# A change to a kernel

A Trainium2 kernel in raw Bass. Each change is traced through the code before it is run; then its result is given, and at the end why.

## The inputs

From the reference program:

~~~python
kernel_name = 'mk_flamingo_gated_d1_seqx_r8_a998d9'
~~~

The reference program's inputs, by name, type and shape:

~~~text
x: float32 [4, 256, 256]
ctx_1024: float32 [4, 256, 128]
g_xattn: float32 [1]
g_ffn: float32 [1]
L0_xattn_in_proj_w: float32 [256, 128]
L0_xattn_conv_w: float32 [256, 4]
L0_xattn_conv_b: float32 [256]
L0_xattn_x_proj_w: float32 [40, 256]
L0_xattn_dt_proj_w: float32 [256, 8]
L0_xattn_dt_proj_b: float32 [256]
L0_xattn_A_log: float32 [256, 16]
L0_xattn_D: float32 [256]
L0_ffn_gate_w: float32 [256, 8]
L0_ffn_w0: float32 [8, 256, 512]
L0_ffn_w1: float32 [8, 256, 512]
L0_ffn_wo: float32 [8, 512, 256]
L0_ffn_decoder_segment_ids: int32 [4, 256]
L0_ffn_decoder_positions: int32 [4, 256]
~~~

## The kernel

This version passes the check below. Parts that the changes do not touch are left out, as marked.

~~~python
from contextlib import ExitStack
import numpy as np
import concourse.bass as bass
from concourse import mybir
F32 = mybir.dt.float32
F32R = mybir.dt.float32r
I32 = mybir.dt.int32
U32 = mybir.dt.uint32
ALU = mybir.AluOpType
ACT = mybir.ActivationFunctionType
AX_X = mybir.AxisListType.X
P = 128
B, L, DX = 4, 256, 256
DM, DI, DS, DC, DR = 128, 256, 16, 4, 8
E, MH, TOPK = 8, 512, 2
TOK = B * L
NBLK = TOK // P
NQ = 2
QB = B // NQ
QT = QB * L
QBLK = QT // P
# ... lines 22 to 25 left out
TURN_X_AT, X_OUT_AT, BASE_AT, BASE_OUT_AT = (17, 29), (22, 34), (23, 35), (28, 40)
ADD_X_AT, ADD_GZ_AT, X2_OUT_AT = ((41, 42), (56, 57)), (43, 44), 49
ROUTER_AT, LOGITS_AT, STATS_AT, RSTD_AT, ROOT_AT = 50, 53, (50, 51, 52), 55, 54
# ... lines 29 to 35 left out
COLS = SLOTS + SLOTS % 2
BC_HI, BC_LO = 32, 64
RING = 4
C_RING = 4
def build(nc, x, ctx_1024, g_xattn, g_ffn, in_proj_w, conv_w, conv_b, x_proj_w, dt_proj_w, dt_proj_b,
          A_log, D, gate_w, w0, w1, wo, out):
    stack = ExitStack()
    with stack:
        def sb(name, shape, dt=F32):
            return stack.enter_context(nc.sbuf_tensor(name, shape, dt))
        def sem(name):
            return stack.enter_context(nc.semaphore(name))
# ... lines 48 to 57 left out
        ctx_sb = early_part(NBLK * DM).rearrange("p (t d) -> p t d", t=NBLK)
        ctxT = early_part(B * (L + DC - 1)).rearrange("p (b l) -> p b l", b=B)
        tapw = early_part(2 * DC * DM).rearrange("p (h k d) -> p h k d", h=2, k=DC)
        tapwT = early_part(2 * DC * P).rearrange("p (h k e) -> p h k e", h=2, k=DC)
        sp_relu, sp_ln, sp_rest = ([early_part(QT) for h in range(2)] for _ in range(3))
# ... lines 63 to 65 left out
        inw = early_part(2 * DM).rearrange("p (h d) -> p h d", h=2)
# ... lines 67 to 71 left out
        xT = sb("xT", [P, 2, QT])
# ... lines 73 to 75 left out
        zs = in_WO(2).rearrange("p e k n -> p (e k n)").rearrange("p (t d) -> p t d", t=NBLK)
        C_rep = in_WO(3).rearrange("p e k n -> p (e k n)").rearrange("p (r t) -> p r t", r=C_RING)
        sel = sb("sel", [P, 2 * DS], F32R)
        at_dA = nc.sbuf_base
        dA = sb("dA", [P, 2, QT])
        at_states = nc.sbuf_base
        states = sb("states", [P, RING, QT])
        at_hC = nc.sbuf_base
        hC = sb("hC", [P, 2, QT])
        at_u = nc.sbuf_base
# ... lines 86 to 91 stand in the diff
        before = sb("before", [P, P])
        Aneg = sb("Aneg", [P, 2, DS])
        xprojT = sb("xprojT", [P, 2, BC_LO + 2 * DS])
# ... lines 95 to 103 stand in the diff
        mv = sb("mv", [P, 2, NBLK, 2])
        vare = sb("vare", [P, 2, NBLK])
        std = sb("std", [P, 2, NBLK])
        rstd = sb("rstd", [P, 2, NBLK])
        nmr = sb("nmr", [P, NBLK])
        gate_sb = sb("gate_sb", [P, 2, E])
        lg = sb("lg", [P, QT])
        xproj_sb = lg[0:DR + 2 * DS, 0:DX]
        diag_D = lg[:, DX:2 * DX].rearrange("p (h e) -> p h e", h=2)
        ended = lg[:, 0:SLOTS * E].rearrange("p (s e) -> p s e", e=E)
        gc, gc_gz = sb("gc", [P, 2, E]), sb("gc_gz", [P, 2, E])
        base = sb("base", [P, NBLK, E])
# ... lines 116 to 120 left out
        result_id = sb("result_id", [P, NQ, TOPK, QBLK])
# ... lines 122 to 154 left out
        sp_exp = [dA[:, h, :] for h in range(2)] + [tapwT[:, h, :, :].rearrange("p k e -> p (k e)") for h in range(2)]
        delta, du = ([t[:, q, h, :] for q in range(NQ) for h in range(2)] for t in (delta_sb, du_sb))
# ... lines 157 to 162 left out
        w_hi, w_lo = (overlay(name, [P, NQ * TOPK * QBLK], at_dA + (6 + i) * 512) for i, name in enumerate(("w_hi", "w_lo")))
        slot_id = overlay("slot_id", [P, NQ * TOPK * QBLK, COLS], at_hC + 2 * DX * 4)
        xT_hi_t = overlay("xT_hi", [P, 2, 2, P], at_states + QT * 4)
        xT_lo_t = overlay("xT_lo", [P, 2, 2, P], at_states)
        hidT_hi, hidT_lo = (overlay(n, [P, 4, P], at_states + b * QT * 4) for n, b in (("hidT_hi", 2), ("hidT_lo", 3)))
        WO_hi, WO_lo = (overlay(n, [P, 4, DX], at_u + b * 4 * DX * 4) for n, b in (("WO_hi", 0), ("WO_lo", 1)))
        xT_hi, xT_lo = ([t[:, i, :, :] for i in range(2)] for t in (xT_hi_t, xT_lo_t))
# ... lines 170 to 176 stand in the diff
        PZ = [stack.enter_context(nc.psum_tensor(f"PZ{i}", [P, 512], F32)) for i in range(2)]
# ... lines 178 to 185 stand in the diff
        XD = [bank[i][0:BC_LO + 2 * DS, :] for i in (4, 5)]
        DRAW = [bank[i] for i in (6, 7, 6, 7)]
        DEC, BCR = bank[0:2], bank[2:4]
# ... lines 189 to 195 stand in the diff
        tanh_ok, stats_ok, std_ok, rstd_ok, zs_ok = map(sem, ("tanh_ok", "stats_ok", "std_ok", "rstd_ok", "zs_ok"))
        inwT_ps_ok, inwT_ok, xi_ps = map(sem, ("inwT_ps_ok", "inwT_ok", "xi_ps"))
        taps_ok = [sem("taps_ok0"), sem("taps_ok1")]
        conv_ps, u_ok, xd_ps, dt_ok, bc_hi, bc_lo, draw_ps, abs_ok, relu_ok, sp_exp_ok, sp_ln_ok, one_plus, rest_ok, base_ok = map(
            sem, ("conv_ps", "u_ok", "xd_ps", "dt_ok", "bc_hi", "bc_lo", "draw_ps", "abs_ok", "relu_ok", "sp_exp_ok", "sp_ln_ok",
                  "one_plus", "rest_ok", "base_ok"))
        delta_ok, du_ok = sem("delta_ok"), sem("du_ok")
        dec_clear, b_ps, c_ps, c_ok = sem("dec_clear"), sem("b_ps"), sem("c_ps"), sem("c_ok")
        diag_ok, gz_ok, x2_ps, logits_ok = sem("diag_ok"), sem("gz_ok"), sem("x2_ps"), sem("logits_ok")
        exp_done, dbu_done, scan_done, hc_done, y_done = map(sem, ("exp_done", "dbu_done", "scan_done", "hc_done", "y_done"))
        row_f_ok = sem("row_f_ok")
        x_stored, row_hot_ok, slot_id_ok, table_ps, y_at_ok, x_at_ok = map(
            sem, ("x_stored", "row_hot_ok", "slot_id_ok", "table_ps", "y_at_ok", "x_at_ok"))
        x2_ok, stats2_ok, std2_ok, rstd2_ok, xn_ok, logit_ps = map(
            sem, ("x2_ok", "stats2_ok", "std2_ok", "rstd2_ok", "xn_ok", "logit_ps"))
        gc_ok, xT_turned, xT_kept, base_ps, base_kept = map(
            sem, ("gc_ok", "xT_turned", "xT_kept", "base_ps", "base_kept"))
        route, mask_ok, rank_ps, egap_ok, slots_ok = map(
            sem, ("route", "mask_ok", "rank_ps", "egap_ok", "slots_ok"))
# ... lines 215 to 221 stand in the diff
                  "y_ps", "y_sb"))
        y_out = [sem("y_out0"), sem("y_out1")]
        slot_hot_ok, wts_ok, slot_w_ok, w_at_ps, w_at_ok = map(sem, ("slot_hot_ok", "wts_ok", "slot_w_ok", "w_at_ps", "w_at_ok"))
        stored = sem("stored")
# ... lines 226 to 235 left out
        def rows_hot(eng, q):
            n = TOPK * QBLK
            rf = row_f[:, q, :, :].rearrange("p k t -> p (k t)").rearrange("p (n o) -> p n o", o=1).to_broadcast((P, n, P))
            ri = iota_row[:, :].rearrange("p (o r) -> p o r", o=1).to_broadcast((P, n, P))
            eng.wait_ge(row_f_ok, 1)
# ... lines 241 to 268 stand in the diff
            store_rows(0)
            sp.wait_ge(exp_done, NT)
            sp.wait_ge(dbu_done, NT)
            load_WO(0)
            load_WO(1)
            sp.wait_ge(hc_done, NT)
            load_WO(3)
            sp.wait_ge(x2_ps, NQ * QB)
# ... lines 277 to 281 left out
        def _(pool):
            pool.memset(ident[:, :], 0.0).then_inc(consts, 1)
            pool.wait_ge(consts, 1)
            pool.affine_select(out=ident[:, :], in_=ident[:, :], compare_op=ALU.not_equal, fill=1.0, base=0,
                               pattern=[[-1, P]], channel_multiplier=1).then_inc(consts, 1)
# ... lines 287 to 290 left out
            pool.memset(before[:, :], 1.0).then_inc(consts, 1)
            pool.memset(carry[:, :, :], 1.0).then_inc(consts, 1)
            pool.wait_ge(consts, 6)
            pool.affine_select(out=before[:, :], in_=before[:, :], compare_op=ALU.is_gt, fill=0.0, base=0,
                               pattern=[[1, P]], channel_multiplier=-1).then_inc(consts, 1)
            pool.memset(carry[:, :, 0:1], 0.0).then_inc(consts, 1)
            for tab, pattern in ((iota_e, [[0, QBLK], [1, E]]), (iota_c, [[0, 1], [1, COLS]]), (iota_k, [[0, E], [P, NBLK]]),
                                 (iota_s, [[1, SLOTS], [0, E]])):
                pool.iota(tab[:, :, :], pattern=pattern, base=0, channel_multiplier=0,
# ... lines 300 to 309 stand in the diff
                pool.tensor_tensor(sp_rest[c], sp_relu[c], sp_rest[c], ALU.subtract).then_inc(base_ok, 1)
            def lower(i):
                pool.wait_ge(W_hi_ok, i + 1)
                pool.tensor_tensor(lo_part(i), whole_part(i), hi_part(i), ALU.subtract).then_inc(W_lo_pool, 1)
            def times_C(at, end):
                for n in range(at, end):
                    pair = n // 2
                    pool.wait_ge(c_ok, pair + 1)
                    pool.wait_ge(scan_done, n + 1)
                    if n >= 2:
                        pool.wait_ge(y_done, n - 1)
# ... lines 321 to 328 stand in the diff
            softplus_base(3)
            times_C(11, NT)
            for i in range(len(SPLIT_AT), POOL_SPLITS):
                lower(i)
            pool.wait_ge(x_stored, 16 * NQ)
# ... lines 334 to 341 left out
            pool.wait_ge(stored, 16 * NQ)
            for s in range(SLOTS):
# ... lines 344 to 347 left out
                pool.wait_ge(y_sb, s + 1)
                pool.indirect_dma_start(out=out, out_offset=bass.IndirectOffsetOnAxis(ap=y_at[:, s:s + 1], axis=0),
# ... lines 350 to 370 stand in the diff
                act.wait_ge(rstd2_ok, 2 * (blocks[-1] // QBLK + 1))
                for i in blocks:
                    act.activation(xn[:, i, :], xs[:, i, :], ACT.Identity, bias=nmr[:, i:i + 1],
                                   scale=rstd[:, 1, i:i + 1]).then_inc(xn_ok, 1)
            def x2_out(q):
                for r in range(QB):
                    b = q * QB + r
                    act.wait_ge(x2_ps, b + 1)
                    act.activation(xs[:, 2 * b:2 * b + 2, :].rearrange("p t d -> p (t d)"), PZ[r][:, :], ACT.Copy).then_inc(x2_ok, 1)
            def x_out(q):
                for k in range(2):
# ... lines 382 to 384 left out
                    act.activation(xT[:, k, :], PZ[k][:, :], ACT.Copy).then_inc(xT_kept, 1)
            def base_out(q):
                act.wait_ge(base_ps, q + 1)
                act.activation(base[:, q * QBLK:(q + 1) * QBLK, :].rearrange("p t e -> p (t e)"), PZ[0][:, 0:QBLK * E], ACT.Copy).then_inc(base_kept, 1)
            def upper(i):
# ... lines 390 to 401 stand in the diff
            act.wait_ge(std_ok, 1)
# ... lines 403 to 423 stand in the diff
                act.activation(DRAW[c], sp_exp[c], ACT.Identity, bias=1.0).then_inc(one_plus, 1)
            def exponent(c):
                act.wait_ge(abs_ok, c + 1)
                act.activation(sp_exp[c], sp_exp[c], ACT.Exp, scale=-1.0).then_inc(sp_exp_ok, 1)
            def logarithm(c):
                act.wait_ge(sp_exp_ok, c + 1)
                if c >= 2:
# ... lines 431 to 437 stand in the diff
                for n in range(at, end):
                    q, pair, h = n // (2 * DS), n // 2, n % 2
# ... lines 440 to 452 left out
                    if h == 0:
# ... lines 454 to 456 left out
                        act.activation(C_rep[:, pair % C_RING, :], BCR[(pair + 1) % 2], ACT.Copy).then_inc(c_ok, 1)
                    act.wait_ge(delta_ok, 2 * q + h + 1)
                    if n >= 2:
                        act.wait_ge(scan_done, n - 1)
                    act.activation(DEC[n % 2].rearrange("p (b l) -> p b l", b=QB)[:, :, 1:L],
                                   delta[2 * q + h].rearrange("p (b l) -> p b l", b=QB)[:, :, 1:L],
                                   ACT.Exp, scale=Aneg[:, h, pair % DS:pair % DS + 1]).then_inc(exp_done, 1)
# ... lines 464 to 475 stand in the diff
            act.wait_ge(dec_clear, 2)
            decay(0, 2)
# ... lines 478 to 481 left out
            magnitude(2)
# ... lines 483 to 493 left out
            logarithm(3)
            decay(13, ROOT_AT)
            root(0)
            act.preload_act_table_set("natural_log_exp_and_others")
            decay(ROOT_AT, NORM_AT[0])
            normed((0, 1))
            decay(NORM_AT[0], NORM_AT[1])
# ... lines 501 to 506 stand in the diff
            act.wait_ge(c_ps, NT // 2)
            for i in range(len(SPLIT_AT), DVE_SPLITS[1]):
# ... lines 509 to 511 left out
            normed(range(QBLK, NBLK))
            act.wait_ge(gap_ok, 1)
            act.activation(egap[:, :], gap[:, :], ACT.Exp).then_inc(egap_ok, 1)
# ... lines 515 to 543 left out
            def y_out_of_bank(s, i, reused):
# ... lines 545 to 547 left out
                act.activation(y_tile[i], bank[7][:, i * DX:(i + 1) * DX], ACT.Copy,
                               scale=w_at[:, bass.ds(s, 1)]).then_inc(y_sb, 1)
# ... lines 550 to 569 left out
            for s in range(SLOTS - 3, SLOTS):
                expert_tile(s, s % 2, 16 * ((s - 1) // 2))
# ... lines 572 to 578 stand in the diff
            pe.wait_ge(ld["inw"], 16)
            for h in range(2):
# ... lines 581 to 625 stand in the diff
                    pe.wait_ge(c_ok, pair)
                pe.matmul(BCR[pair % 2], sel[:, pair % DS:pair % DS + 1].to_broadcast((P, P)), BC[:, pair // DS, :], start=True, stop=True).then_inc(b_ps, 1)
            def spread_C(pair):
                pe.wait_ge(bc_lo, pair // DS + 1)
                if pair:
                    pe.wait_ge(dbu_done, 2 * pair)
                pe.matmul(BCR[(pair + 1) % 2], sel[:, DS + pair % DS:DS + pair % DS + 1].to_broadcast((P, P)), BC[:, pair // DS, :], start=True, stop=True).then_inc(c_ps, 1)
            def sum_states(n):
                q, m, h = n // (2 * DS), n // 2 % DS, n % 2
# ... lines 635 to 640 stand in the diff
                pe.matmul(PY[:, h, :], ident[:, :], hC[:, n % 2, :], start=False, stop=(m == DS - 1)).then_inc(y_done, 1)
            def through(at, end):
                for n in range(at, end):
# ... lines 644 to 649 left out
            def turn_x(q):
                if q:
                    pe.wait_ge(base_kept, q)
                else:
# ... lines 654 to 660 stand in the diff
                pe.wait_ge(gc_ok, 1)
                for r in range(QBLK):
                    for k in range(2):
                        mm = pe.matmul(PZ[0][:, r * E:(r + 1) * E], xT[:, k, r * P:(r + 1) * P], gc[:, k, :], start=(k == 0), stop=(k == 1))
                mm.then_inc(base_ps, 1)
            def add_x(q, r):
# ... lines 667 to 670 left out
                    pe.wait_ge(base_kept, NQ)
                for l in range(2):
# ... lines 673 to 682 stand in the diff
                for h in range(2):
                    pe.wait_ge(gz_ok, 2 * q + h + 1)
                    if not q:
# ... lines 686 to 692 stand in the diff
                pe.wait_ge(mask_ok, 1)
                m = mask[:, :, :, :].rearrange("p q t e -> p (q t e)")
                pe.matmul(RANKS[:, 0:NBLK * E], before[:, :], m, start=True, stop=True)
# ... lines 696 to 705 stand in the diff
            turn_x(0)
            through(TURN_X_AT[0] + 1, BASE_AT[0] + 1)
# ... lines 708 to 712 left out
            at = BASE_AT[1] + 1
            for r in range(QB):
                through(at, ADD_X_AT[0][r] + 1)
                add_x(0, r)
                at = ADD_X_AT[0][r] + 1
            for r in range(QB):
                through(at, ADD_GZ_AT[r] + 1)
                add_gz(0, r)
                at = ADD_GZ_AT[r] + 1
            through(at, ROUTER_AT + 1)
            router(0)
            at = ROUTER_AT + 1
            for r in range(QB):
                through(at, ADD_X_AT[1][r] + 1)
                add_x(1, r)
                at = ADD_X_AT[1][r] + 1
# ... lines 729 to 744 left out
            for j in range(n):
                if j % (n // NQ) == 0:
                    pe.wait_ge(row_hot_ok, j // (n // NQ) + 1)
                mm = pe.matmul(TABLE[:, 0:COLS], row_hot[:, j, :], slot_id[:, j, :], start=(j == 0), stop=(j == n - 1))
# ... lines 749 to 786 left out
            def down(s, i):
# ... lines 788 to 791 left out
                for n, (x, w) in enumerate(((hidT_hi, WO_hi), (hidT_hi, WO_lo), (hidT_lo, WO_hi))):
# ... lines 793 to 796 left out
                    for k in range(4):
                        mm = pe.matmul(bank[7][:, i * DX:(i + 1) * DX], x[:, k, :], w[:, k, :],
# ... lines 799 to 827 left out
        @block.vector
        def _(dve):
# ... lines 830 to 841 stand in the diff
            dve.wait_ge(stats_ok, NBLK)
            for i in range(NBLK):
                dve.bn_aggr(mv[:, 0, i, :], stats[:, 0, i, :]).then_inc(stats_ok, 1)
            dve.wait_ge(stats_ok, 2 * NBLK)
            dve.tensor_scalar(vare[:, 0, :], mv[:, 0, :, 1], EPS, None, ALU.add).then_inc(stats_ok, 1)
            def tap(h, back):
# ... lines 848 to 896 stand in the diff
                    dve.tensor_scalar(sp_rest[c], sp_exp[c], 1.0, None, ALU.add).then_inc(one_plus, 1)
# ... lines 898 to 914 stand in the diff
                dve.wait_ge(du_ok, 2 * q + h + 1)
                if n >= RING:
                    dve.wait_ge(hc_done, n - RING + 1)
                dve.tensor_tensor(states[:, n % RING, :], BCR[pair % 2], du[2 * q + h], ALU.mult).then_inc(dbu_done, 1)
            def scan(n):
                dve.wait_ge(exp_done, n + 1)
                dve.wait_ge(dbu_done, n + 1)
                dve.tensor_tensor_scan(states[:, n % RING, :], DEC[n % 2], states[:, n % RING, :], 0.0,
                                       ALU.mult, ALU.add).then_inc(scan_done, 1)
            def through(at, end):
                for n in range(at, end):
                    if n + 1 < NT:
                        drive(n + 1)
                    scan(n)
# ... lines 929 to 934 stand in the diff
                dve.tensor_tensor(zh, PY[:, h, :].rearrange("p (r l) -> p r l", r=QB), zh, ALU.mult).then_inc(gz_ok, 1)
            def row_stats(q, r):
                b = q * QB + r
                dve.wait_ge(x2_ok, b + 1)
                for i in range(2 * b, 2 * b + 2):
                    dve.bn_stats(stats[:, 1, i, :], xs[:, i, :]).then_inc(stats2_ok, 1)
            def variance(q):
                base = q * (2 * QBLK + 1)
# ... lines 943 to 1001 left out
                return steps[0]
            def need(step):
# ... lines 1004 to 1010 stand in the diff
                link(dve.tensor_copy(blocksum[:, :, :], RANKS[:, 64:64 + NBLK * E].rearrange("p (t e) -> p e t", e=E)))
                link(dve.tensor_tensor_scan(upto[:, :, :].rearrange("p e t -> p (e t)"), carry[:, :, :].rearrange("p e t -> p (e t)"),
                                            blocksum[:, :, :].rearrange("p e t -> p (e t)"), 0.0, ALU.mult, ALU.add))
                before_block = mark(dve.tensor_tensor(blocksum[:, :, :], upto[:, :, :], blocksum[:, :, :], ALU.subtract))
                cnt = upto[:, :, NBLK - 1:NBLK].to_broadcast((P, E, NBLK))
# ... lines 1016 to 1177 left out
~~~

## The check

Each version is built for the chip and then run in the instruction-level simulator with its race detector on. The run must end, and the outputs must be finite and agree with the reference within bounds. A version can fail by a data race, a semaphore race, a deadlock, NaN or inf, wrong values, a read of memory that it has not written, or a refusal by the build. The simulator fills memory that was never written with NaN and refuses most reads of bytes that still belong to an earlier tile.

## Change 1, to the kernel above

~~~diff
--- before.py
+++ after.py
@@ -86,6 +86,8 @@
         u = sb("u", [P, NQ, 2, QT])
         xn = u[:, :, :, :].rearrange("p q h t -> p (q h t)").rearrange("p (t d) -> p t d", t=NBLK)
         xs = sb("xs", [P, NBLK, DX])
+        x_cols = xs[:, :, :].rearrange("p t (d k) -> p t k d", k=2)
+        z_cols = zs.rearrange("p t (l r) -> p t r l", r=2)
         ident = sb("ident", [P, P])
         ones = sb("ones", [P, P])
         scaled_id = sb("scaled_id", [P, P])
@@ -95,9 +97,10 @@
         dtw_sb = sb("dtw_sb", [P, 2, DR])
         dtwT = sb("dtwT", [DR, 2, P])
         convw = sb("convw", [P, 2, DC])
-        cols = sb("cols", [P, 3, 2])
+        cols = sb("cols", [P, 2, 3])
         scratch = sb("scratch", [1, 1])
-        vec_rows = sb("vec_rows", [6, P])
+        vec_rows = sb("vec_rows", [3, DI])
+        neg_id = sb("neg_id", [P, P])
         gates = sb("gates", [P, 2])
         tg = sb("tg", [P, 2])
         stats = sb("stats", [P, 2, NBLK, 6])
@@ -170,7 +173,7 @@
         W0_hi, W1_hi = overlay("W0_hi", [P, E, 2, MH], at_W0_hi), overlay("W1_hi", [P, E, 2, MH], at_W1_hi)
         W0_lo, W1_lo = overlay("W0_lo", [P, E, 2, MH], at_W), overlay("W1_lo", [P, E, 2, MH], at_W + E * 2 * MH * 4)
         y_tile = [lg[:, i * DX:(i + 1) * DX] for i in range(2)]
-        dt_lo = xT[0:DR, :, :]
+        dt_w = xT[:, 0, :].rearrange("p (h e) -> p h e", h=2)
         PD = [stack.enter_context(nc.psum_tensor(f"PD{i}", [P, 512], F32)) for i in range(2)]
         PU = [stack.enter_context(nc.psum_tensor(f"PU{i}", [P, 512], F32)) for i in range(2)]
         PY = stack.enter_context(nc.psum_tensor("PY", [P, 2, QT], F32))
@@ -178,8 +181,9 @@
         bank = [PD[0][:, :], PD[1][:, :], PU[0][:, :], PU[1][:, :], PY[:, 0, :], PY[:, 1, :], PZ[0][:, :], PZ[1][:, :]]
         xprojT_ps = [bank[3][:, h * 64:h * 64 + DR + 2 * DS] for h in range(2)]
         dtwT_ps = [bank[3][0:DR, (h + 1) * P:(h + 2) * P] for h in range(2)]
-        cols_ps = bank[3][:, 3 * P:3 * P + 6]
+        cols_ps = [bank[3][:, 3 * P + 3 * h:3 * P + 3 * (h + 1)] for h in range(2)]
         gate_sum = bank[3][:, 3 * P + 8:3 * P + 8 + E]
+        dt_w_ps = bank[6]
         inwT_ps = bank[0][:, 0:2 * P]
         CONV = [bank[i] for i in (0, 1)]
         XI = [bank[i] for i in (2, 5)]
@@ -189,7 +193,7 @@
         LOGITS, RANKS = ((bank[7], bank[7]), (bank[0], bank[1])), bank[2]
         TABLE, WARMED = bank[3], bank[4]
         x_rows = nc.dram_tensor("x_rows", [TOK, DX], F32, kind="Internal").ap()
-        ld = {n: sem("ld_" + n) for n in ("ctx", "inw", "convw", "small", "x", "gates", "w", "wo")}
+        ld = {n: sem("ld_" + n) for n in ("ctx", "inw", "convw", "small", "rest", "x", "gates", "w", "wo")}
         consts = sem("consts")
         tapw_ok, ctxT_ps, ctxT_ok, tapT_ps, tapT_ok = map(sem, ("tapw_ok", "ctxT_ps", "ctxT_ok", "tapT_ps", "tapT_ok"))
         smallT_ps, small_ok, Aexp_ok, Aneg_ok, sel_ok = map(sem, ("smallT_ps", "small_ok", "Aexp_ok", "Aneg_ok", "sel_ok"))
@@ -215,7 +219,8 @@
         W_hi_ok, W_lo_pool, W_lo_dve, xT_split = map(sem, ("W_hi_ok", "W_lo_pool", "W_lo_dve", "xT_split"))
         w_hi_ok, w_lo_ok = sem("w_hi_ok"), sem("w_lo_ok")
         gap_ok, cols_ok, table_set = sem("gap_ok"), sem("cols_ok"), sem("table_set")
-        silu_table = sem("silu_table")
+        silu_table, neg_ok = sem("silu_table"), sem("neg_ok")
+        dtwT_ok, dt_w_made, dt_w_ok, tapw_act, first_tap, base_sum = map(sem, ("dtwT_ok", "dt_w_made", "dt_w_ok", "tapw_act", "first_tap", "base_sum"))
         x_in = [sem("x_in0"), sem("x_in1")]
         xT_ps, xT_ok, g_ps, u_ps, silu_ok, hid_ok, hidT_ps, hidT_ok, hidT_split, WO_ok, WO_split, y_ps, y_sb = map(
             sem, ("xT_ps", "xT_ok", "g_ps", "u_ps", "silu_ok", "hid_ok", "hidT_ps", "hidT_ok", "hidT_split", "WO_ok", "WO_split",
@@ -241,28 +246,32 @@
             eng.tensor_tensor(row_hot[:, q * n:(q + 1) * n, :], ri, rf, ALU.is_equal).then_inc(row_hot_ok, 1)
         def delta_and_du(eng, c):
             eng.wait_ge(sp_ln_ok, c + 1)
-            eng.wait_ge(base_ok, c + 1)
-            eng.tensor_tensor(delta[c], sp_ln[c], sp_rest[c], ALU.add).then_inc(delta_ok, 1)
+            if c < 2:
+                eng.wait_ge(base_sum, c + 1)
+                eng.tensor_tensor(delta[c], DRAW[c], sp_ln[c], ALU.add).then_inc(delta_ok, 1)
+            else:
+                eng.wait_ge(base_ok, c - 1)
+                eng.tensor_tensor(delta[c], sp_ln[c], sp_rest[c], ALU.add).then_inc(delta_ok, 1)
             eng.wait_ge(delta_ok, c + 1)
             eng.tensor_tensor(du[c], delta[c], u[:, c // 2, c % 2, :], ALU.mult).then_inc(du_ok, 1)
         @block.sync
         def _(sp):
-            sp.dma_start(ctx_sb, ctx_1024.rearrange("b (r p) d -> p (b r) d", p=P)).then_inc(ld["ctx"], 16)
-            sp.dma_start(inw, in_proj_w.rearrange("(h p) d -> p h d", p=P)).then_inc(ld["inw"], 16)
-            sp.dma_start(convw[:, :, :], conv_w.rearrange("(h p) k -> p h k", p=P)).then_inc(ld["convw"], 16)
-            sp.dma_start(xs[:, :, :], x.rearrange("b (r p) d -> p (b r) d", p=P)).then_inc(ld["x"], 16)
-            sp.wait_ge(ld["small"], 16 * 7)
+            sp.dma_start(ctx_sb.rearrange("p (b r) d -> p b r d", r=2), ctx_1024.rearrange("b (p r) d -> p b r d", p=P)).then_inc(ld["ctx"], 16)
+            sp.dma_start(inw, in_proj_w.rearrange("(p h) d -> p h d", p=P)).then_inc(ld["inw"], 16)
+            sp.dma_start(xs[:, :, :].rearrange("p (b r) d -> p b r d", r=2), x.rearrange("b (p r) d -> p b r d", p=P)).then_inc(ld["x"], 16)
+            sp.wait_ge(ld["small"], 16 * 5)
+            sp.wait_ge(ld["rest"], 16 * 2)
             sp.wait_ge(ld["x"], 16)
             for e in range(E):
                 sp.dma_start(W0[:, e, :, :], w0[e].rearrange("(k p) m -> p k m", p=P)).then_inc(ld["w"], 16)
                 sp.dma_start(W1[:, e, :, :], w1[e].rearrange("(k p) m -> p k m", p=P)).then_inc(ld["w"], 16)
             def store_rows(q):
                 sp.wait_ge(xn_ok, QBLK * (q + 1))
-                sp.dma_start(x_rows[q * QT:(q + 1) * QT, :].rearrange("(t p) d -> p t d", p=P),
-                             xn[:, q * QBLK:(q + 1) * QBLK, :]).then_inc(x_stored, 16)
+                sp.dma_start(x_rows[q * QT:(q + 1) * QT, :].rearrange("(b p r) d -> p b r d", p=P, r=2),
+                             xn[:, q * QBLK:(q + 1) * QBLK, :].rearrange("p (b r) d -> p b r d", r=2)).then_inc(x_stored, 16)
                 sp.wait_ge(x2_ok, (q + 1) * QB)
-                sp.dma_start(out[q * QT:(q + 1) * QT, :].rearrange("(t p) d -> p t d", p=P),
-                             xs[:, q * QBLK:(q + 1) * QBLK, :]).then_inc(stored, 16)
+                sp.dma_start(out[q * QT:(q + 1) * QT, :].rearrange("(b p r) d -> p b r d", p=P, r=2),
+                             xs[:, q * QBLK:(q + 1) * QBLK, :].rearrange("p (b r) d -> p b r d", r=2)).then_inc(stored, 16)
             def load_WO(n):
                 for e in range(2 * n, 2 * n + 2):
                     sp.dma_start(WO[:, e, :, :], wo[e].rearrange("(k p) n -> p k n", p=P)).then_inc(ld["wo"], 16)
@@ -300,10 +309,15 @@
                           allow_small_or_imprecise_dtypes=True).then_inc(consts, 1)
             pool.iota(iota_row[:, :], pattern=[[1, P]], base=0, channel_multiplier=0,
                       allow_small_or_imprecise_dtypes=True).then_inc(consts, 1)
-            pool.iota(result_id[:, :, :, :], pattern=[[QT, NQ], [0, TOPK], [P, QBLK]], base=1, channel_multiplier=1,
-                      allow_small_or_imprecise_dtypes=True).then_inc(consts, 1)
+            for q in range(NQ):
+                pool.iota(result_id[:, q, :, :].rearrange("p k (b r) -> p k b r", r=2), pattern=[[0, TOPK], [L, QB], [1, 2]], base=q * QT + 1,
+                          channel_multiplier=2, allow_small_or_imprecise_dtypes=True).then_inc(consts, 1)
             pool.iota(spare_id[:, :], pattern=[[0, 1]], base=TOK + 1, channel_multiplier=1,
                       allow_small_or_imprecise_dtypes=True).then_inc(consts, 1)
+            pool.memset(neg_id[:, :], 0.0).then_inc(neg_ok, 1)
+            pool.wait_ge(neg_ok, 1)
+            pool.affine_select(out=neg_id[:, :], in_=neg_id[:, :], compare_op=ALU.not_equal, fill=-1.0, base=0,
+                               pattern=[[-1, P]], channel_multiplier=1).then_inc(neg_ok, 1)
             def softplus_base(c):
                 pool.wait_ge(relu_ok, c + 1)
                 pool.wait_ge(rest_ok, c + 1)
@@ -321,8 +335,6 @@
                     pool.tensor_tensor(hC[:, n % 2, :], states[:, n % RING, :], C_rep[:, pair % C_RING, :], ALU.mult).then_inc(hc_done, 1)
                     if n in SPLIT_AT:
                         lower(SPLIT_AT.index(n))
-            softplus_base(0)
-            softplus_base(1)
             times_C(0, 10)
             softplus_base(2)
             times_C(10, 11)
@@ -350,21 +362,35 @@
                                         in_=y_tile[s % 2], in_offset=None, compute_op=ALU.add).then_inc(y_out[s % 2], 16)
         @block.scalar
         def _(act):
+            act.dma_start(convw[:, :, :], conv_w.rearrange("(p h) k -> p h k", p=P)).then_inc(ld["convw"], 16)
+            act.dma_start(xproj_sb[:, :], x_proj_w).then_inc(ld["small"], 16)
+            act.dma_start(dtw_sb[:, :, :], dt_proj_w.rearrange("(p h) r -> p h r", p=P)).then_inc(ld["small"], 16)
             for v, vec in enumerate((conv_b, dt_proj_b, D)):
-                act.dma_start(vec_rows[2 * v:2 * v + 2, :], vec.rearrange("(h p) -> h p", p=P)).then_inc(ld["small"], 16)
-            act.dma_start(xproj_sb[:, :], x_proj_w).then_inc(ld["small"], 16)
-            act.dma_start(dtw_sb[:, :, :], dt_proj_w.rearrange("(h p) r -> p h r", p=P)).then_inc(ld["small"], 16)
-            act.dma_start(Aneg[:, :, :], A_log.rearrange("(h p) n -> p h n", p=P)).then_inc(ld["small"], 16)
-            act.dma_start(gate_sb[:, :, :], gate_w.rearrange("(k p) e -> p k e", p=P)).then_inc(ld["small"], 16)
+                act.dma_start(vec_rows[v:v + 1, :], vec.rearrange("(a n) -> a n", a=1)).then_inc(ld["small"], 16)
+            act.dma_start(gate_sb[:, :, :], gate_w.rearrange("(p k) e -> p k e", p=P)).then_inc(ld["rest"], 16)
+            act.dma_start(Aneg[:, :, :], A_log.rearrange("(p h) n -> p h n", p=P)).then_inc(ld["rest"], 16)
             for i, gv in enumerate((g_xattn, g_ffn)):
                 act.dma_start(gates[:, i:i + 1], gv.rearrange("(a n) -> a n", a=1).to_broadcast((P, 1))).then_inc(ld["gates"], 16)
+            act.wait_ge(ld["inw"], 16)
+            act.wait_ge(ld["convw"], 16)
+            for k in range(DC):
+                act.activation(tapw[:, 1, k, :], inw[:, 1, :], ACT.Copy, scale=convw[:, 1, k:k + 1]).then_inc(tapw_act, 1)
             act.wait_ge(inwT_ps_ok, 1)
             act.activation(inwT, inwT_ps, ACT.Copy).then_inc(inwT_ok, 1)
             for h in range(2):
                 act.wait_ge(tapT_ps, h + 1)
                 act.activation(tapwT[:, h, :, :].rearrange("p k e -> p (k e)"), bank[6 + h], ACT.Copy).then_inc(tapT_ok, 1)
-            act.wait_ge(ld["gates"], 32)
-            act.activation(tg[:, :], gates[:, :], ACT.Tanh).then_inc(tanh_ok, 1)
+            act.wait_ge(smallT_ps, 1)
+            act.activation(dtwT[:, :, :].rearrange("r h e -> r (h e)"), bank[3][0:DR, P:3 * P], ACT.Copy).then_inc(dtwT_ok, 1)
+            for h in range(2):
+                act.activation(cols[:, h, :], cols_ps[h], ACT.Copy).then_inc(cols_ok, 1)
+                src = xprojT_ps[h][:, DR:DR + 2 * DS].rearrange("p (o n) -> p o n", o=1).to_broadcast((P, 2, 2 * DS))
+                act.activation(xprojT[:, h, BC_HI:].rearrange("p (r n) -> p r n", r=2), src, ACT.Copy).then_inc(small_ok, 1)
+            for h in range(2):
+                act.wait_ge(xi_ps, h + 1)
+                act.activation(u[:, 1, h, :], XI[h], ACT.Copy, scale=convw[:, h, DC - 1:DC]).then_inc(first_tap, 1)
+            act.wait_ge(dt_w_made, 1)
+            act.activation(dt_w.rearrange("p h e -> p (h e)"), dt_w_ps, ACT.Copy).then_inc(dt_w_ok, 1)
             act.wait_ge(stats_ok, NBLK * 2 + 1)
             act.activation(std[:, 0, :], vare[:, 0, :], ACT.Sqrt).then_inc(std_ok, 1)
             def normed(blocks):
@@ -390,12 +416,12 @@
                 act.activation(hi_part(i), whole_part(i), ACT.Copy).then_inc(W_hi_ok, 1)
             def silu_u(c):
                 q, h = divmod(c, 2)
-                act.wait_ge(cols_ok, 1)
+                act.wait_ge(cols_ok, 2)
                 if q:
-                    act.wait_ge(taps_ok[h], DC)
+                    act.wait_ge(taps_ok[h], DC - 1)
                 else:
                     act.wait_ge(conv_ps, c + 1)
-                act.activation(u[:, q, h, :], u[:, q, h, :] if q else CONV[c], ACT.Silu, bias=cols[:, 0, h:h + 1]).then_inc(u_ok, 1)
+                act.activation(u[:, q, h, :], u[:, q, h, :] if q else CONV[c], ACT.Silu, bias=cols[:, h, 0:1]).then_inc(u_ok, 1)
             def silu_z(i):
                 act.activation(zs[:, i, :], xs[:, i, :], ACT.Silu, bias=nmr[:, i:i + 1],
                                scale=rstd[:, 0, i:i + 1]).then_inc(zs_ok, 1)
@@ -403,21 +429,22 @@
             act.activation(scratch[:, :], std[0:1, 0, 0:1], ACT.Silu).then_inc(silu_table, 1)
             silu_u(0)
             act.wait_ge(rstd_ok, 2)
-            for i in range(3):
+            for i in range(4):
                 silu_z(i)
-            for c in range(1, 2 * NQ):
+            silu_u(1)
+            for c in range(2, 2 * NQ):
                 silu_u(c)
-            for i in range(3, NBLK):
-                silu_z(i)
-            act.preload_act_table_set("natural_log_exp_and_others")
-            act.wait_ge(ld["small"], 16 * 7)
-            act.activation(Aneg[:, :, :], Aneg[:, :, :], ACT.Exp).then_inc(Aexp_ok, 1)
+            act.wait_ge(ld["gates"], 32)
+            act.activation(tg[:, :], gates[:, :], ACT.Tanh).then_inc(tanh_ok, 1)
             def magnitude(c):
-                act.wait_ge(relu_ok, c + 1)
-                act.activation(sp_exp[c], DRAW[c], ACT.Abs, bias=cols[:, 1, c % 2:c % 2 + 1]).then_inc(abs_ok, 1)
+                if c < 2:
+                    act.wait_ge(draw_ps, c + 1)
+                else:
+                    act.wait_ge(relu_ok, c + 1)
+                act.activation(sp_exp[c], DRAW[c], ACT.Abs, bias=cols[:, c % 2, 1:2]).then_inc(abs_ok, 1)
             def positive(c):
                 act.wait_ge(draw_ps, c + 1)
-                act.activation(sp_relu[c], DRAW[c], ACT.Relu, bias=cols[:, 1, c % 2:c % 2 + 1]).then_inc(relu_ok, 1)
+                act.activation(sp_relu[c], DRAW[c], ACT.Relu, bias=cols[:, c % 2, 1:2]).then_inc(relu_ok, 1)
             def plus_one(c):
                 act.wait_ge(relu_ok, c + 1)
                 act.wait_ge(sp_exp_ok, c + 1)
@@ -431,7 +458,7 @@
                     act.wait_ge(rest_ok, c + 1)
                 act.activation(sp_ln[c], sp_exp[c], ACT.Ln, bias=1.0).then_inc(sp_ln_ok, 1)
             def rows_hi(q):
-                act.wait_ge(dt_ok, q + 1)
+                act.wait_ge(xd_ps, q + 1)
                 act.wait_ge(consts, 3)
                 act.activation(BC[0:BC_LO + 2 * DS, q, :], XD[q], ACT.Copy).then_inc(bc_hi, 1)
             def decay(at, end):
@@ -464,12 +491,15 @@
             def root(q):
                 act.wait_ge(stats2_ok, (q + 1) * (2 * QBLK + 1))
                 act.activation(std[:, 1, q * QBLK:(q + 1) * QBLK], vare[:, 1, q * QBLK:(q + 1) * QBLK], ACT.Sqrt).then_inc(std2_ok, 1)
+            magnitude(0)
+            act.preload_act_table_set("natural_log_exp_and_others")
+            act.wait_ge(ld["rest"], 16 * 2)
+            act.activation(Aneg[:, :, :], Aneg[:, :, :], ACT.Exp).then_inc(Aexp_ok, 1)
+            exponent(0)
             rows_hi(0)
-            magnitude(0)
+            logarithm(0)
             magnitude(1)
-            exponent(0)
             exponent(1)
-            logarithm(0)
             logarithm(1)
             rows_hi(1)
             act.wait_ge(Aneg_ok, 1)
@@ -501,6 +531,9 @@
             normed((2, 3))
             decay(NORM_AT[1], NT)
             act.wait_ge(exp_done, NT)
+            act.preload_act_table_set("silu_and_others")
+            for i in (QBLK, QBLK + 2, QBLK + 1, QBLK + 3):
+                silu_z(i)
             act.wait_ge(silu_table, 1)
             act.activation(scratch[:, :], std[0:1, 0, 0:1], ACT.Sqrt).then_inc(table_set, 1)
             act.wait_ge(b_ps, NT // 2)
@@ -572,7 +605,9 @@
             y_out_of_bank(SLOTS - 1, (SLOTS - 1) % 2, 16 * ((SLOTS - 1) // 2))
         @block.tensor
         def _(pe):
-            pe.wait_ge(consts, 3)
+            pe.wait_ge(consts, 2)
+            for _ in range(8):
+                pe.matmul(bank[3][:, 0:P], ident[:, :], ident[:, :], start=True, stop=True)
             pe.wait_ge(ld["ctx"], 16)
             for t in range(NBLK):
                 pe.transpose(bank[4 + t // 4][:, (t % 4) * P:(t % 4 + 1) * P], ctx_sb[:, t, :], ident[:, :]).then_inc(ctxT_ps, 1)
@@ -581,45 +616,63 @@
                 mm = pe.transpose(inwT_ps[:, h * P:(h + 1) * P], inw[:, h, :], ident[:, :])
             mm.then_inc(inwT_ps_ok, 1)
             for h in range(2):
-                pe.wait_ge(tapw_ok, DC * (h + 1))
+                pe.wait_ge(tapw_act if h else tapw_ok, DC)
                 for k in range(DC):
                     mm = pe.transpose(bank[6 + h][:, k * P:(k + 1) * P], tapw[:, h, k, :], ident[:, :])
                 mm.then_inc(tapT_ps, 1)
+            pe.wait_ge(ld["small"], 16 * 5)
+            for h in range(2):
+                pe.transpose(dtwT_ps[h], dtw_sb[:, h, :], ident[:, :])
+            for h in range(2):
+                pe.transpose(cols_ps[h], vec_rows[:, :].rearrange("v (e h) -> v h e", h=2)[:, h, :], ident[0:3, 0:3])
+                mm = pe.transpose(xprojT_ps[h], xproj_sb[:, :].rearrange("k (e h) -> k h e", h=2)[:, h, :], ident[0:DR + 2 * DS, 0:DR + 2 * DS])
+            mm.then_inc(smallT_ps, 1)
             pe.wait_ge(ctxT_ok, 3)
             pe.wait_ge(inwT_ok, 1)
             for h in range(2):
                 pe.matmul(XI[h].rearrange("p (b l) -> p b l", b=QB), inwT[:, h * P:(h + 1) * P], ctxT[:, QB:, DC - 1:],
                           start=True, stop=True).then_inc(xi_ps, 1)
-            pe.wait_ge(ld["small"], 16 * 7)
-            for h in range(2):
-                pe.transpose(xprojT_ps[h], xproj_sb[:, h * P:(h + 1) * P], ident[0:DR + 2 * DS, 0:DR + 2 * DS])
-                pe.transpose(dtwT_ps[h], dtw_sb[:, h, :], ident[:, :])
-            pe.wait_ge(consts, 4)
-            for k in range(2):
-                pe.matmul(gate_sum, ones[:, :], gate_sb[:, k, :], start=(k == 0), stop=(k == 1))
-            pe.transpose(cols_ps, vec_rows[:, :], ident[0:6, 0:6]).then_inc(smallT_ps, 1)
-            for h in range(2):
+            def conv(h):
                 pe.wait_ge(tapT_ok, h + 1)
                 for k in range(DC):
                     mm = pe.matmul(CONV[h].rearrange("p (b l) -> p b l", b=QB), tapwT[:, h, k, :],
                                    ctxT[:, 0:QB, k:k + L], start=(k == 0), stop=(k == DC - 1))
                 mm.then_inc(conv_ps, 1)
+            conv(0)
+            pe.wait_ge(tapT_ok, 2)
+            pe.wait_ge(dtwT_ok, 1)
+            for h in range(2):
+                mm = pe.matmul(dt_w_ps[:, h * DI:(h + 1) * DI], xproj_sb[0:DR, :].rearrange("k (e h) -> k h e", h=2)[:, h, :],
+                               dtwT[:, :, :].rearrange("r h e -> r (h e)"), start=(h == 0), stop=(h == 1))
+            mm.then_inc(dt_w_made, 1)
+            conv(1)
             def x_dbl(q):
                 for h in range(2):
                     mm = pe.matmul(XD[q], xprojT[:, h, :], u[:, q, h, :], start=(h == 0), stop=(h == 1))
                 mm.then_inc(xd_ps, 1)
-            def delta_raw(q):
-                pe.wait_ge(dt_ok, q + 1)
+            def delta_raw(c):
+                q, to = divmod(c, 2)
                 for h in range(2):
-                    if q:
-                        pe.wait_ge(abs_ok, h + 1)
-                    pe.matmul(DRAW[2 * q + h], dtwT[:, h, :], dt_lo[:, q, :], start=True, stop=True).then_inc(draw_ps, 1)
-            pe.wait_ge(small_ok, 4)
-            pe.wait_ge(u_ok, 2)
+                    pe.wait_ge(u_ok, 2 * q + h + 1)
+                    mm = pe.matmul(DRAW[c], dt_w[:, h, to * P:(to + 1) * P], u[:, q, h, :], start=(h == 0), stop=(h == 1))
+                mm.then_inc(draw_ps, 1)
+            pe.wait_ge(dt_w_ok, 1)
+            delta_raw(0)
+            pe.wait_ge(small_ok, 3)
             x_dbl(0)
-            delta_raw(0)
-            pe.wait_ge(u_ok, 4)
-            x_dbl(1)
+            delta_raw(1)
+            pe.wait_ge(ld["rest"], 16 * 2)
+            pe.wait_ge(consts, 4)
+            for k in range(2):
+                mm = pe.matmul(gate_sum, ones[:, :], gate_sb[:, k, :], start=(k == 0), stop=(k == 1))
+            mm.then_inc(smallT_ps, 1)
+            def softplus_sum(c):
+                pe.wait_ge(relu_ok, c + 1)
+                pe.wait_ge(abs_ok, c + 1)
+                pe.matmul(DRAW[c], ident[:, :], sp_relu[c], start=True, stop=False)
+                pe.wait_ge(neg_ok, 2)
+                pe.wait_ge(rest_ok, c + 1)
+                pe.matmul(DRAW[c], neg_id[:, :], sp_rest[c], start=False, stop=True).then_inc(base_sum, 1)
             def spread_B(pair):
                 pe.wait_ge(bc_lo, pair // DS + 1)
                 if pair:
@@ -635,6 +688,7 @@
                 if m == 0:
                     if q:
                         pe.wait_ge(gz_ok, h + 1)
+                    pe.wait_ge(bc_lo, 2)
                     pe.wait_ge(diag_ok, 2)
                     pe.matmul(PY[:, h, :], diag_D[:, h, :], u[:, q, h, :], start=True, stop=False)
                 pe.wait_ge(hc_done, n + 1)
@@ -654,7 +708,7 @@
                     pe.wait_ge(delta_ok, 2 * NQ)
                 for k in range(2):
                     for r in range(QBLK):
-                        mm = pe.transpose(PZ[k][:, r * P:(r + 1) * P], xs[:, q * QBLK + r, k * P:(k + 1) * P], ident[:, :])
+                        mm = pe.transpose(PZ[k][:, r * P:(r + 1) * P], x_cols[:, q * QBLK + r, k, :], ident[:, :])
                     mm.then_inc(xT_turned, 1)
             def base_logits(q):
                 pe.wait_ge(xT_kept, 2 * q + 2)
@@ -673,10 +727,10 @@
                     pe.matmul(PZ[r][:, l * DX:(l + 1) * DX], ident[:, :], xs[:, q * QBLK + 2 * r + l, :], start=(l == 0), stop=False)
             def add_gz(q, r):
                 pe.wait_ge(gz_ok, 2 * q + 2)
+                x2 = PZ[r][:, :].rearrange("p (l e h) -> p l h e", l=2, h=2)
                 for l in range(2):
                     for h in range(2):
-                        at = l * DX + h * P
-                        mm = pe.matmul(PZ[r][:, at:at + P], zs[:, q * QBLK + 2 * r + h, l * P:(l + 1) * P], scaled_id[:, :], start=False, stop=(l == 1 and h == 1))
+                        mm = pe.matmul(x2[:, l, h, :], z_cols[:, q * QBLK + 2 * r + h, l, :], scaled_id[:, :], start=False, stop=(l == 1 and h == 1))
                 mm.then_inc(x2_ps, 1)
             def router(q):
                 pe.wait_ge(gc_ok, 3)
@@ -686,7 +740,7 @@
                         pe.wait_ge(x2_ok, QB)
                     for r in range(QBLK):
                         at = h * 64 + r * E
-                        mm = pe.matmul(LOGITS[q][h][:, at:at + E], zs[:, q * QBLK + 2 * (r // 2) + h, r % 2 * P:(r % 2 + 1) * P],
+                        mm = pe.matmul(LOGITS[q][h][:, at:at + E], z_cols[:, q * QBLK + 2 * (r // 2) + h, r % 2, :],
                                        gc_gz[:, h, :], start=True, stop=True)
                     mm.then_inc(logit_ps, 1)
             def ranks():
@@ -696,10 +750,18 @@
                 pe.matmul(RANKS[:, 64:64 + NBLK * E], ones[:, :], m, start=True, stop=True).then_inc(rank_ps, 1)
             pe.wait_ge(sel_ok, 1)
             pe.wait_ge(consts, 7)
+            pe.wait_ge(gc_ok, 1)
             spread_B(0)
             spread_C(0)
+            softplus_sum(0)
+            pe.wait_ge(u_ok, 4)
+            pe.wait_ge(taps_ok[1], DC - 1)
+            x_dbl(1)
+            softplus_sum(1)
             spread_B(1)
-            delta_raw(1)
+            for c in range(2, 2 * NQ):
+                pe.wait_ge(delta_ok, c - 1)
+                delta_raw(c)
             spread_C(1)
             spread_B(2)
             through(0, TURN_X_AT[0] + 1)
@@ -830,12 +892,13 @@
             dve.memset(ctxT[:, :, 0:DC - 1], 0.0).then_inc(ctxT_ok, 1)
             dve.wait_ge(ld["inw"], 16)
             dve.wait_ge(ld["convw"], 16)
-            for h in range(2):
-                for k in range(DC):
-                    dve.tensor_scalar(tapw[:, h, k, :], inw[:, h, :], convw[:, h, k:k + 1], None, ALU.mult).then_inc(tapw_ok, 1)
+            for k in range(DC):
+                dve.tensor_scalar(tapw[:, 0, k, :], inw[:, 0, :], convw[:, 0, k:k + 1], None, ALU.mult).then_inc(tapw_ok, 1)
             for q in range(NQ):
                 dve.wait_ge(ctxT_ps, 4 * (q + 1))
-                dve.tensor_copy(ctxT[:, q * QB:(q + 1) * QB, DC - 1:], bank[4 + q].rearrange("p (b l) -> p b l", b=QB)).then_inc(ctxT_ok, 1)
+                dve.tensor_copy(ctxT[:, q * QB:(q + 1) * QB, DC - 1:].rearrange("p b (l r) -> p b r l", r=2),
+                                bank[4 + q].rearrange("p (b r l) -> p b r l", b=QB, r=2)).then_inc(ctxT_ok, 1)
+            dve.memset(xprojT[:, :, 0:BC_HI], 0.0).then_inc(small_ok, 1)
             dve.wait_ge(ld["x"], 16)
             for i in range(NBLK):
                 dve.bn_stats(stats[:, 0, i, :], xs[:, i, :]).then_inc(stats_ok, 1)
@@ -848,49 +911,42 @@
                 q_u = u[:, 1, h, :].rearrange("p (b l) -> p b l", b=QB)
                 xi = XI[h].rearrange("p (b l) -> p b l", b=QB)
                 w = convw[:, h, DC - 1 - back:DC - back]
-                if back == 0:
-                    dve.wait_ge(xi_ps, h + 1)
-                    dve.tensor_scalar(q_u, xi, w, None, ALU.mult).then_inc(taps_ok[h], 1)
+                if back == 1:
+                    dve.wait_ge(first_tap, h + 1)
                 else:
-                    dve.wait_ge(taps_ok[h], back)
-                    dve.scalar_tensor_tensor(out=q_u[:, :, back:], in0=xi[:, :, 0:L - back], scalar=w, in1=q_u[:, :, back:],
-                                             op0=ALU.mult, op1=ALU.add).then_inc(taps_ok[h], 1)
-            tap(0, 0)
-            tap(1, 0)
+                    dve.wait_ge(taps_ok[h], back - 1)
+                dve.scalar_tensor_tensor(out=q_u[:, :, back:], in0=xi[:, :, 0:L - back], scalar=w, in1=q_u[:, :, back:],
+                                         op0=ALU.mult, op1=ALU.add).then_inc(taps_ok[h], 1)
+            tap(0, 1)
+            tap(1, 1)
             dve.wait_ge(std_ok, 1)
             dve.reciprocal(rstd[:, 0, :], std[:, 0, :]).then_inc(rstd_ok, 1)
             dve.wait_ge(rstd_ok, 1)
             dve.scalar_tensor_tensor(out=nmr[:, :], in0=mv[:, 0, :, 0], scalar=-1.0, in1=rstd[:, 0, :],
                                      op0=ALU.mult, op1=ALU.mult).then_inc(rstd_ok, 1)
-            dve.wait_ge(smallT_ps, 1)
-            dve.tensor_copy(cols[:, :, :].rearrange("p v h -> p (v h)"), cols_ps).then_inc(cols_ok, 1)
-            dve.memset(xprojT[:, :, DR:BC_HI], 0.0).then_inc(small_ok, 1)
-            for h in range(2):
-                dve.tensor_copy(xprojT[:, h, 0:DR], xprojT_ps[h][:, 0:DR])
-                src = xprojT_ps[h][:, DR:DR + 2 * DS].rearrange("p (o n) -> p o n", o=1).to_broadcast((P, 2, 2 * DS))
-                dve.tensor_copy(xprojT[:, h, BC_HI:].rearrange("p (r n) -> p r n", r=2), src).then_inc(small_ok, 1)
-            dve.tensor_copy(dtwT[:, :, :].rearrange("r h e -> r (h e)"), bank[3][0:DR, P:3 * P]).then_inc(small_ok, 1)
-            for back in range(1, DC):
+            for back in range(2, DC):
                 for h in range(2):
                     tap(h, back)
-            dve.scalar_tensor_tensor(out=gc[:, :, :], in0=gate_sum.rearrange("p (o e) -> p o e", o=1).to_broadcast((P, 2, E)), scalar=-1.0 / DX,
-                                     in1=gate_sb[:, :, :], op0=ALU.mult, op1=ALU.add).then_inc(gc_ok, 1)
-            dve.wait_ge(gc_ok, 1)
-            dve.tensor_scalar(gc_gz[:, :, :], gc[:, :, :], tg[:, 0:1], None, ALU.mult).then_inc(gc_ok, 1)
-            dve.wait_ge(small_ok, 4)
+            def centred_gate():
+                dve.wait_ge(smallT_ps, 2)
+                dve.wait_ge(small_ok, 3)
+                dve.scalar_tensor_tensor(out=gc[:, :, :], in0=gate_sum.rearrange("p (o e) -> p o e", o=1).to_broadcast((P, 2, E)), scalar=-1.0 / DX,
+                                         in1=gate_sb[:, :, :], op0=ALU.mult, op1=ALU.add).then_inc(gc_ok, 1)
+                dve.wait_ge(gc_ok, 1)
+                dve.wait_ge(tanh_ok, 1)
+                dve.tensor_scalar(gc_gz[:, :, :], gc[:, :, :], tg[:, 0:1], None, ALU.mult).then_inc(gc_ok, 1)
+                dve.tensor_scalar(scaled_id[:, :], ident[:, :], tg[:, 0:1], None, ALU.mult).then_inc(gc_ok, 1)
+            dve.wait_ge(cols_ok, 2)
+            dve.wait_ge(small_ok, 3)
             for h in range(2):
-                dve.tensor_scalar(diag_D[:, h, :], ident[:, :], cols[:, 2, h:h + 1], None, ALU.mult).then_inc(diag_ok, 1)
-            dve.tensor_scalar(scaled_id[:, :], ident[:, :], tg[:, 0:1], None, ALU.mult).then_inc(gc_ok, 1)
-            def dt_out(q):
-                dve.wait_ge(xd_ps, q + 1)
-                dve.tensor_copy(dt_lo[:, q, :], XD[q][0:DR, :]).then_inc(dt_ok, 1)
+                dve.tensor_scalar(diag_D[:, h, :], ident[:, :], cols[:, h, 2:3], None, ALU.mult).then_inc(diag_ok, 1)
             def rows_lo(q):
                 dve.wait_ge(bc_hi, q + 1)
                 rows = slice(BC_LO, BC_LO + 2 * DS)
                 dve.tensor_tensor(BC[rows, q, :], XD[q][rows, :], BC[rows, q, :], ALU.subtract).then_inc(bc_lo, 1)
             def relu(c):
-                dve.wait_ge(draw_ps, c + 1)
-                dve.tensor_scalar(sp_relu[c], DRAW[c], cols[:, 1, c % 2:c % 2 + 1], 0.0, ALU.add, ALU.max).then_inc(relu_ok, 1)
+                dve.wait_ge(abs_ok, c + 1)
+                dve.tensor_scalar(sp_relu[c], DRAW[c], cols[:, c % 2, 1:2], 0.0, ALU.add, ALU.max).then_inc(relu_ok, 1)
             def rounding(c):
                 if c < 2:
                     dve.wait_ge(sp_exp_ok, c + 1)
@@ -898,17 +954,16 @@
                 dve.wait_ge(one_plus, c + 1)
                 dve.scalar_tensor_tensor(out=sp_rest[c], in0=sp_rest[c] if c < 2 else DRAW[c], scalar=1.0, in1=sp_exp[c],
                                          op0=ALU.subtract, op1=ALU.subtract).then_inc(rest_ok, 1)
-            dt_out(0)
             relu(0)
+            rows_lo(0)
+            rounding(0)
             relu(1)
-            rows_lo(0)
+            centred_gate()
             dve.wait_ge(Aexp_ok, 1)
             dve.tensor_scalar(Aneg[:, :, :], Aneg[:, :, :], -1.0, None, ALU.mult).then_inc(Aneg_ok, 1)
             for i in range(2):
                 dve.memset(DEC[i].rearrange("p (b l) -> p b l", b=QB)[:, :, 0:1], 0.0).then_inc(dec_clear, 1)
-            rounding(0)
             rounding(1)
-            dt_out(1)
             def drive(n):
                 q, pair, h = n // (2 * DS), n // 2, n % 2
                 dve.wait_ge(b_ps, pair + 1)
@@ -929,6 +984,7 @@
             def gated(q, h):
                 it = 2 * q + h
                 dve.wait_ge(y_done, NT // NQ * q + 2 * DS - 1 + h)
+                dve.wait_ge(zs_ok, QBLK * q + QB * (h + 1) if q else QBLK)
                 if it:
                     dve.wait_ge(gz_ok, it)
                 zh = zs[:, :, :].rearrange("p (r h) l -> p h r l", h=2)[:, h, 2 * q:2 * q + 2, :]
@@ -1004,7 +1060,7 @@
                 dve.wait_ge(route, step)
             def places():
                 dve.wait_ge(rank_ps, 1)
-                dve.wait_ge(consts, 15)
+                dve.wait_ge(consts, 16)
                 n = NQ * TOPK * QBLK
                 of_n = lambda t: t[:, :, :, :].rearrange("p q k t -> p (q k t)")
                 rk = rank[:, :, :, :].rearrange("p q t e -> p (q t) e")
~~~

### Trace

1. Hunks in order.
   - SBUF and PSUM names: `x_cols`, `z_cols`, `cols` [P,2,3], `vec_rows` [3,DI], new `neg_id`, `dt_w` in `xT[:,0,:]`, `cols_ps` pair, `dt_w_ps = bank[6]`.
   - Semaphores: `ld["rest"]`, `neg_ok`, `dtwT_ok`, `dt_w_made`, `dt_w_ok`, `tapw_act`, `first_tap`, `base_sum`.
   - `delta_and_du` reads `DRAW[c]` for c<2. DMAs use a (p r) or (p h) layout. `result_id` takes two iotas.
   - Pool drops `softplus_base(0)` and `(1)`.
   - ACT takes small DMAs, half of `tapw`, the bank 3 copies, the first tap and a late `silu_z`.
   - PE gets warm-up matmuls, fused `dt_w`, `delta_raw(c)`, `softplus_sum`.
   - DVE gets shorter taps, `centred_gate` and a `zs_ok` wait. `places` waits for 16.

2. Layout. Token 2p+r sits in partition p, block 2b+r. The ctx transpose of t=2b+r leaves columns (b r l), and the copy goes to `"p b (l r) -> p b r l"`, restoring time order. Channels are 2p+h in `inw`, `convw`, `dtw_sb`, `Aneg`, and by `(e h)` in `xproj_sb` and `vec_rows`. `x_dbl` therefore sums matching rows.

3. Does the gate path agree? Rows of `xs` in block 2b+h are row 2p+h, the same channel as `u` half h. `add_gz` with l=1, h=0 writes columns 256, 258, ...; its stationary is `z_cols[..., 1, :]`, odd times, the rows held by the xs block +1 that `add_x` adds. `gate_w` by (p k) matches `x_cols`, and `gc_gz[:, h, :]` matches z half h. Values agree.

4. Row ids. For q=1, b=1, r=1, p=127: 512+1+256+1+254=1024, the last one-based token. `x_rows` and `out` use `(b p r)`, the same map. `consts`: 2 for ident, 2 in left-out lines, before and carry make 6, then 7, 8, four iotas 12, `iota_row` 13, `result_id` 15, spare 16. `places` waits 16, so it covers all.

5. `dt_w` arithmetic. The h=0 matmul writes bank 6 columns 0:256 with start; h=1 writes 256:512 with start false. Does the second add to old transposes? The Trainium skill's PSUM page says the first-matmul flag clears written bits over the whole bank and quadrants written, so h=1 overwrites. PE waited `tapT_ok` 2, so both old tap reads are over. Result: row 2p+h of input against dt output (to, e), which is what `dt_w[:, h, to*P:(to+1)*P]` supplies. `delta_raw(0)` overwrites bank 6 only after `dt_w_ok` 1.

6. Bank 3. Warm-up uses 0:128, then dtwT 128:384, cols 384:390, xproj 0:40 and 64:104, gate 392:400. ACT copies after `smallT_ps` 1. The gate matmul follows `small_ok` 3 (one DVE memset, two ACT copies), so those reads ended. DVE reads `gate_sum` after `smallT_ps` 2; `spread_C(0)` follows `gc_ok` 1. `xprojT` 0:32 is zeroed and 32:96 copied, so every column is written. The shared waits on `small_ok` take the full total, hence one meaning.

7. Taps. ACT writes `u[:,1,h,:]` from `XI[h]` and raises `first_tap`; DVE `tap(h,1)` waits h+1. Then back=2 waits 1, back=3 waits 2, total 3=DC-1. Can ACT and DVE meet in a bank? `tap(0,1)` reads bank 2 while ACT reads bank 5; `tap(1,1)` waits 2. `x_dbl(1)` overwrites bank 5 after `taps_ok[1]` 3. `spread_B(0)` overwrites bank 2 after `gc_ok` 1, issued on DVE behind all taps; the skill's PSUM page gives that queue strict FIFO, and the increment sits on an engine instruction. No overlap.

8. Softplus c=0. `magnitude(0)` reads bank 6 after `draw_ps` 1; `relu(0)` after `abs_ok` 1; `softplus_sum(0)` after both, starting with relu and adding the negated rest once `neg_ok` 2 and `rest_ok` 1 arrive. DVE reads after `base_sum` 1, with one PSUM input. `delta_raw(2)` waits `delta_ok` 1, `delta_raw(3)` waits 2. Could `one_plus` or `relu_ok` be raised early by ACT for c=2? That needs `draw_ps` 3, behind PE's `rest_ok` 2 and `relu_ok` 2. For c=2 the base wait is 1 and for c=3 it is 2, matching Pool's two remaining calls. Pool never calls `delta_and_du` on the printed lines, so no GPSIMD PSUM read appears.

9. Cycle search at start-up. PE: small transposes, XI, conv(0), `dtwT_ok`, dt_w, conv(1). ACT: tapT copies, dtwT, cols, first taps, then `dt_w_made`; each needs only earlier PE work. ACT `silu_u(0)`, four `silu_z` (rstd from DVE, behind std), `silu_u(1)`. PE then makes draw 1, xd 1, draw 2, gate sum. DVE runs relu(0), rows_lo(0), rounding(0), relu(1), centred_gate; tanh is already queued on ACT before `magnitude(0)`. ACT's `rows_hi(1)` needs `xd_ps` 2, which needs `rest_ok` 1 and `u_ok` 4, both available. `spread_B(1)` needs `c_ok` 1 from `decay(0,2)`, whose inputs include `Aneg_ok`, `dec_clear` 2 and delta_ok 1 and 2. No cycle on printed lines; the DVE calls after the definitions are left out.

10. PY against XD. `sum_states` now waits `bc_lo` 2 before its first diagonal write to banks 4 or 5. `rows_lo(q)` raises it after `bc_hi`, so ACT and DVE reads are finished. Its second call is in a left-out line; the unchanged `spread_B(16)` wait on `bc_lo` 2 shows it occurs, and its inputs do not need PY.

11. Late `silu_z`. Blocks 4, 6, 5, 7 are made after all decays; `gated(1,0)` waits 6 (blocks 4, 6), `gated(1,1)` waits 8. `xs[:,4:8]` is overwritten only by `x2_out(1)`, downstream of the gate. `nmr[:,4:8]` belongs to the second half; the variance body is left out. The first half waits 4. `load_WO(2)`, the region of `zs`, is not among the loads printed before the `x2_ps` wait.

12. Other counts. `ld["small"]` gets xproj, dtw, three vectors = 5; `rest` gets 2. `gc_ok` reaches 3 in order. SBUF grows by 512 bytes for `neg_id` and 512 for `vec_rows`; the total cannot be formed. `dt_w` is reused by `x_out` only after PE's turn, behind `delta_raw(3)`.

13. Weighing: no fault is certain on the printed lines. The riskiest new access is the PE sum written back into `DRAW[c]`, closed by `relu_ok`, `abs_ok`, `base_sum` and `delta_ok`. Residual doubt lies in left-out DVE calls, SBUF space and the new table set. The forecast is a pass.

Verdict before the run: it passes the check (chance of passing: 77 in 100).

### Result

The version passed the check.

## Why change 1 passed

A near version failed with a data race:

~~~text
RaceCondition: Single-core race (core 0)
WRITE(dtwT) without proper synchronization with prior op READ(dtwT) which is PE instruction #40, but this WRITE is only synchronized with PE instructions through #32.
Prior Instruction I-1539 :  PE Matmult out=[dt.float32@PZ0_set+256:[[512, 128], [1, 256]]] in=[dt.float32@dtwT_set:[[256, 8], [1, 256]], dt.float32@lg_set+1:[[512, 8], [2, 128]]] start_tensor_calc=False stop_tensor_calc=True tile_size=(32, 128) tile_position=(0, 0)  update:S[dt_w_made]++1
[cut]
~~~

From that version to this one (the hunks that bear on the fault; 3 others are left out):

~~~diff
--- before.py
+++ after.py
@@ -221,5 +221,5 @@
         gap_ok, cols_ok, table_set = sem("gap_ok"), sem("cols_ok"), sem("table_set")
         silu_table, neg_ok = sem("silu_table"), sem("neg_ok")
-        dt_w_made, dt_w_ok, tapw_act, first_tap, base_sum = map(sem, ("dt_w_made", "dt_w_ok", "tapw_act", "first_tap", "base_sum"))
+        dtwT_ok, dt_w_made, dt_w_ok, tapw_act, first_tap, base_sum = map(sem, ("dtwT_ok", "dt_w_made", "dt_w_ok", "tapw_act", "first_tap", "base_sum"))
         x_in = [sem("x_in0"), sem("x_in1")]
         xT_ps, xT_ok, g_ps, u_ps, silu_ok, hid_ok, hidT_ps, hidT_ok, hidT_split, WO_ok, WO_split, y_ps, y_sb = map(
@@ -382,5 +382,5 @@
                 act.activation(tapwT[:, h, :, :].rearrange("p k e -> p (k e)"), bank[6 + h], ACT.Copy).then_inc(tapT_ok, 1)
             act.wait_ge(smallT_ps, 1)
-            act.activation(dtwT[:, :, :].rearrange("r h e -> r (h e)"), bank[3][0:DR, P:3 * P], ACT.Copy).then_inc(small_ok, 1)
+            act.activation(dtwT[:, :, :].rearrange("r h e -> r (h e)"), bank[3][0:DR, P:3 * P], ACT.Copy).then_inc(dtwT_ok, 1)
             for h in range(2):
                 act.activation(cols[:, h, :], cols_ps[h], ACT.Copy).then_inc(cols_ok, 1)
@@ -641,5 +641,5 @@
             conv(0)
             pe.wait_ge(tapT_ok, 2)
-            pe.wait_ge(small_ok, 1)
+            pe.wait_ge(dtwT_ok, 1)
             for h in range(2):
                 mm = pe.matmul(dt_w_ps[:, h * DI:(h + 1) * DI], xproj_sb[0:DR, :].rearrange("k (e h) -> k h e", h=2)[:, h, :],
~~~

The easiest place to break is the new PE product that reads `dtwT`. ACT writes those bytes and raises `dtwT_ok`; PE issues `pe.wait_ge(dtwT_ok, 1)` before the two matmuls. That semaphore has one increment in the printed code, the copy itself, so the value 1 can only mean that `dtwT` has landed.

The near version raised `small_ok` after the copy and waited for `small_ok` 1. DVE raises the same semaphore after `dve.memset(xprojT[:, :, 0:BC_HI], 0.0)`, so its four increments had two producers. The memset alone could release PE before ACT had copied.

The message fits: the WRITE of `dtwT` is not ordered after PE instruction #40, and its printed prior instruction is the matmul reading `dtwT_set` and raising `dt_w_made`. The write was synchronized only through PE #32, likely by ACT's `act.wait_ge(smallT_ps, 1)`. The message names the pair; that the memset released PE is read from the code.

The remaining `small_ok` waits ask for 3, the full total of one memset and two ACT copies, so no single producer can satisfy them. The deciding rule, that a wait proves a producer finished only if no other set of increments can reach its value, comes from the code; the unordered pair comes from the message. On a chip PE could read unwritten bytes; that is not run.

The trace in hindsight. The forecast was right, but no step closed the risk that the near version shows. Step 9 only lists `dtwT_ok` in the start-up order while searching for a cycle, and never asks who can raise it. Step 6 came closest: its `small_ok` total of 3 recounts as one memset and two ACT copies, and it explains why those waits hold. Step 13 named the sum in `DRAW[c]` as the riskiest access, while the near failure lay in `dtwT`.

Step 10 inferred the second `rows_lo` call from an unchanged wait, step 11 left the `variance` body open, and step 12 formed no space total. The pass settles the SBUF doubt of steps 12 and 13 for the build, and the doubts over the left-out DVE calls and the table set for the simulator only.

To carry over. When a change adds a consumer that waits for a low value of a semaphore, list every engine that increments it and check whether another producer alone can reach that value before the needed write.
